# A change to a kernel

A Trainium2 kernel in raw Bass. Each change is traced through the code before it is run; then its result is given, and at the end why.

## The inputs

The reference program's inputs, by name, type and shape:

~~~text
L0_attn_x: float32 [4, 512, 128]
L0_attn_Wq: float32 [128, 1024]
L0_attn_Wk: float32 [128, 1024]
L0_attn_Wv: float32 [128, 1024]
L0_attn_Wo: float32 [1024, 128]
L0_attn_bo: float32 [128]
L0_ffn_gate_w: float32 [128, 8]
L0_ffn_gate_b: float32 [8]
L0_ffn_W1: float32 [8, 128, 512]
L0_ffn_b1: float32 [8, 512]
L0_ffn_W2: float32 [8, 512, 128]
L0_ffn_b2: float32 [8, 128]
L0_c: float32 [4, 128]
L0_wmod: float32 [128, 768]
L1_attn_Wq: float32 [128, 128]
L1_attn_bq: float32 [128]
L1_attn_Wkd: float32 [128, 64]
L1_attn_bkd: float32 [64]
L1_attn_Wku: float32 [32, 256]
L1_attn_bku: float32 [256]
L1_attn_Wo: float32 [128, 128]
L1_attn_bo: float32 [128]
L1_ffn_gate_w: float32 [8, 128]
L1_ffn_w1: float32 [8, 448, 128]
L1_ffn_w2: float32 [8, 128, 448]
L1_ffn_w3: float32 [8, 448, 128]
L1_c: float32 [4, 128]
L1_wmod: float32 [128, 768]
L2_attn_norm_w: float32 [128]
L2_attn_W_in: float32 [128, 192]
L2_attn_b_in: float32 [192]
L2_attn_W_x: float32 [64, 64]
L2_attn_b_x: float32 [64]
L2_attn_W_dt: float32 [64, 64]
L2_attn_b_dt: float32 [64]
L2_attn_W_out: float32 [64, 128]
L2_attn_b_out: float32 [128]
L2_ffn_gate_w: float32 [15, 128]
L2_ffn_fc1_w: float32 [15, 256, 128]
L2_ffn_fc1_b: float32 [15, 256]
L2_ffn_geglu_mult: float32 [15, 128]
L2_ffn_fc2_w: float32 [15, 128, 128]
L2_ffn_fc2_b: float32 [15, 128]
L2_ffn_s_fc1_w: float32 [512, 128]
L2_ffn_s_fc1_b: float32 [512]
L2_ffn_s_geglu_mult: float32 [256]
L2_ffn_s_fc2_w: float32 [128, 256]
L2_ffn_s_fc2_b: float32 [128]
L2_c: float32 [4, 128]
L2_wmod: float32 [128, 768]
L3_attn_Wq: float32 [128, 1024]
L3_attn_Wk: float32 [128, 1024]
L3_attn_Wv: float32 [128, 1024]
L3_attn_Wo: float32 [1024, 128]
L3_attn_bo: float32 [128]
L3_ffn_rms_w: float32 [128]
L3_ffn_gate_w: float32 [64, 128]
L3_ffn_w13: float32 [64, 128, 128]
L3_ffn_w2: float32 [64, 64, 128]
L3_ffn_sw_gate: float32 [128, 64]
L3_ffn_sw_up: float32 [128, 64]
L3_ffn_sw_down: float32 [64, 128]
L3_c: float32 [4, 128]
L3_wmod: float32 [128, 768]
~~~

## The kernel

This version passes the check below. Parts that the changes do not touch are left out, as marked.

~~~python
from contextlib import ExitStack, contextmanager
import concourse.bass as bass
from concourse import mybir
import numpy as np
ALU = mybir.AluOpType
ACT = mybir.ActivationFunctionType
F32 = mybir.dt.float32
F32R = mybir.dt.float32r
BF16 = mybir.dt.bfloat16
I32 = mybir.dt.int32
U32 = mybir.dt.uint32
AX_X = mybir.AxisListType.X
P = 128
B = 4
S = 512
Q = S // P
NT = B * Q
T = B * S
# ... lines 19 to 27 left out
        self.sem = sem
        self.base = 0
# ... lines 30 to 36 left out
def signal(core, name):
    if name not in core.signals:
        core.signals[name] = Signal(core.ctx.enter_context(core.nc.semaphore(name)))
    return core.signals[name]
def stage_ends(core, **totals):
    for name, total in totals.items():
        core.signals[name].base += total
def three_passes(pe, out, w_hi, w_lo, a_hi, a_lo, start=True):
    pe.matmul(out, w_hi, a_hi, start=start, stop=False, skip_group_check=True)
    pe.matmul(out, w_hi, a_lo, start=False, stop=False, skip_group_check=True)
    return pe.matmul(out, w_lo, a_hi, start=False, stop=True, skip_group_check=True)
def setup(core, x, ct, wmod):
    nc = core.nc
    sb = lambda name, shape, dt=F32: core.ctx.enter_context(nc.sbuf_tensor(name, shape, dt))
    core.x = sb("x_tok", [P, NT, P])
    core.h = sb("h_feat", [P, T])
    core.ident = sb("ident", [P, P])
    core.ident_bf = sb("ident_bf", [P, P], BF16)
    core.mask = sb("causal_mask", [P, P], BF16)
    core.gate_f = sb("gate_feat", [P, 2, LAYERS, B])
    core.own_tile = sb("own_tile", [P, S])
    core.ones = sb("ones", [P, P])
    core.ones_r = sb("ones_r", [P, P], F32R)
    core.shift = sb("shift", [P, LAYERS, 2, B])
    core.scale = sb("scale", [P, LAYERS, 2, B])
    core.gate = sb("gate", [P, LAYERS, 2, B, P])
    core.g_rows = nc.dram_tensor("g_rows", [17, T], F32).ap()
    core.zeros = sb("zeros", [P, 1024])
    core.slots_in = nc.dram_tensor("slots_in", [L3_SLOTS, P], F32).ap()
    core.slots_out = nc.dram_tensor("slots_out", [L3_SLOTS, P], F32).ap()
# ... lines 67 to 69 left out
    (loaded, consts, silu_c, mod_psum, mod_free, gate_step, gate_psum, by_act, by_dve) = (signal(core, n) for n in (
        "loaded", "consts", "silu_c", "mod_psum", "mod_free", "gate_step", "gate_psum", "gate_by_act", "gate_by_dve"))
    rows = [(l, k) for l in range(LAYERS) for k in range(2)]
    with ExitStack() as ctx:
        tmp = lambda name, shape, dt=F32: ctx.enter_context(nc.sbuf_tensor(name, shape, dt))
# ... lines 75 to 81 left out
        with nc.Block() as block:
            @block.sync
            def _(sp):
# ... lines 85 to 88 left out
                for k in range(ZERO_FILLS):
                    part = L3_SLOTS // ZERO_FILLS
                    sp.dma_start(core.slots_in[k * part:(k + 1) * part, :].rearrange("(p r) d -> p (r d)", p=P),
                                 core.zeros[:]).then_inc(zeroed.sem, 16)
                sp.wait_ge(*x_loaded(16))
            @block.gpsimd
            def _(pool):
                pool.memset(core.zeros[:], 0.0).then_inc(consts.sem, 1)
# ... lines 97 to 102 left out
                pool.affine_select(out=core.own_tile[:], in_=core.own_tile[:], compare_op=ALU.not_equal, fill=1.0,
                                   base=0, pattern=[[-1, Q], [0, P]], channel_multiplier=1).then_inc(consts.sem, 1)
                for m in (core.ident, core.ident_bf):
                    pool.affine_select(out=m[:], in_=m[:], compare_op=ALU.not_equal, fill=1.0, base=0,
                                       pattern=[[-1, P]], channel_multiplier=1).then_inc(consts.sem, 1)
                pool.affine_select(out=core.mask[:], in_=core.mask[:], compare_op=ALU.is_ge, fill=NEG, base=0,
                                   pattern=[[-1, P]], channel_multiplier=1).then_inc(consts.sem, 1)
            @block.scalar
            def _(act):
                act.wait_ge(*loaded(32))
                act.activation(sc[:], c_sb[:], ACT.Silu).then_inc(silu_c.sem, 1)
                for n, (l, k) in enumerate(rows):
                    if n % 2:
                        act.wait_ge(*gate_psum(n + 1))
                        act.copy(core.gate[:, l, k], gate_ps[:, n % 4]).then_inc(by_act.sem, 1)
# ... lines 118 to 136 left out
            def _(dve):
# ... lines 138 to 148 left out
                for half in range(2):
                    dve.tensor_copy(core.shift[:, :, half, :], mod_ps[:, 2 + 2 * half]).then_inc(mod_free.sem, 1)
# ... lines 151 to 156 left out
    stage_ends(core, loaded=32, x_loaded=16, consts=CONSTS, silu_c=1, mod_psum=1, mod_free=4, gate_step=4,
               gate_psum=2 * LAYERS, gate_by_act=LAYERS, gate_by_dve=LAYERS)
def layer_norm(core, layer, half):
# ... lines 160 to 163 left out
    with ExitStack() as ctx:
        tmp = lambda name, shape, dt=F32: ctx.enter_context(nc.sbuf_tensor(f"{name}_{layer}{half}", shape, dt))
# ... lines 166 to 176 left out
        with nc.Block() as block:
# ... lines 178 to 210 left out
            def _(act):
# ... lines 212 to 220 left out
                def modulate(b):
                    act.wait_ge(*tr(b + 1))
                    act.activation(core.h[:, b * S:(b + 1) * S], ps[:, b % 2, :], ACT.Identity,
                                   bias=core.shift[:, layer, half, b:b + 1],
                                   scale=core.scale[:, layer, half, b:b + 1]).then_inc(done.sem, 1)
# ... lines 226 to 243 left out
    stage_ends(core, ln_stats=B, ln_aggr=B, ln_var=B, ln_std=B, ln_rstd=B, ln_shift=B, ln_normed_dve=B,
# ... lines 245 to 247 left out
def values(core, name, source, w, bias, width):
    nc = core.nc
    loaded, vps, va, vd, v_ones = (signal(core, n) for n in ("loaded", "v_psum", "v_by_act", "v_by_dve", "v_ones"))
    w_cleared = signal(core, "w_cleared")
# ... lines 252 to 257 left out
    with ExitStack() as ctx:
        w_sb = ctx.enter_context(nc.sbuf_tensor(f"wv_{name}", [P, width], F32))
# ... lines 260 to 305 left out
    stage_ends(core, loaded=16 if bias is None else 32, v_psum=len(jobs), v_by_act=len(jobs) // 2,
             v_by_dve=len(jobs) // 2, v_ones=2,
             w_cleared=0 if bias is None else 1)
def values_by_parts(core, name, w, width):
    nc = core.nc
    loaded, vps, va, vd, w_high, w_split, h_high, h_split = (signal(core, n) for n in (
# ... lines 312 to 314 left out
    with ExitStack() as ctx:
        tmp = lambda n, dt=F32: ctx.enter_context(nc.sbuf_tensor(f"{n}_{name}", [P, width], dt))
        w_sb, w_hi, w_lo = tmp("wv"), tmp("wv_high", F32R), tmp("wv_low", F32R)
# ... lines 318 to 321 left out
        with nc.Block() as block:
# ... lines 323 to 326 left out
            def _(pe):
                for n, (t, c) in enumerate(jobs):
                    if t == 0:
                        pe.wait_ge(*w_split(c + 1))
# ... lines 331 to 335 left out
                    three_passes(pe, ps[:, n % 4, :], core.h_hi[:, at], core.h_lo[:, at], w_hi[:, columns(c)],
                                 w_lo[:, columns(c)]).then_inc(vps.sem, 1)
            @block.scalar
            def _(act):
                def high(b):
                    act.copy(core.h_hi[:, tokens(b)], core.h[:, tokens(b)]).then_inc(h_high.sem, 1)
                high(0)
                act.wait_ge(*loaded(16))
                for c in range(width // C):
                    act.copy(w_hi[:, columns(c)], w_sb[:, columns(c)]).then_inc(w_high.sem, 1)
                for n, (t, c) in enumerate(jobs):
                    if t % Q == 0 and c == 0 and t // Q + 1 < B:
                        high(t // Q + 1)
                    if n % 2:
                        act.wait_ge(*vps(n + 1))
                        act.copy(v[:, t, columns(c)], bank(n)).then_inc(va.sem, 1)
            @block.vector
            def _(dve):
# ... lines 354 to 358 left out
                for c in range(width // C):
                    dve.wait_ge(*w_high(c + 1))
                    dve.tensor_tensor(w_lo[:, columns(c)], w_sb[:, columns(c)], w_hi[:, columns(c)].bitcast(F32),
                                      ALU.subtract).then_inc(w_split.sem, 1)
                for n, (t, c) in enumerate(jobs):
                    if t % Q == 0 and c == 0 and t // Q + 1 < B:
                        low(t // Q + 1)
                    if n % 2 == 0:
                        dve.wait_ge(*vps(n + 1))
                        dve.tensor_copy(v[:, t, columns(c)], bank(n)).then_inc(vd.sem, 1)
    stage_ends(core, loaded=16, v_psum=len(jobs), v_by_act=len(jobs) // 2, v_by_dve=len(jobs) // 2,
               w1_high=width // C, w1_split=width // C, h_high=B, h_split=B)
def wide_attention(core, layer, causal, wq, wk, wo, bo):
    nc = core.nc
    G, DV, SCALE = 8, 64, 64 ** -0.5
# ... lines 374 to 386 stand in the diff
        psum = lambda name, shape: ctx.enter_context(nc.psum_tensor(f"{name}_{layer}", shape, F32))
        wq_s, wk_s = tmp("wq_slot", [P, 2, P]), tmp("wk_slot", [P, 2, P])
        w_hi, w_lo = tmp("w_high", [P, 2, 2, P], F32R), tmp("w_low", [P, 2, 2, P], F32R)
        wo_sb, bo_sb, bog = tmp("wo_sb", [P, G, P]), tmp("bo_sb", [P, P]), tmp("bo_gated", [P, P])
        q_st, q_b = tmp("q_parts", [P, QR, S], F32R), tmp("q_parts_b", [P, QR, S], F32R)
        k_a, k_b = tmp("k_parts_a", [P, 4, S], F32R), tmp("k_parts_b", [P, 4, S], F32R)
        pt = tmp("probs_t", [P, 4, Q, S])
# ... lines 394 to 407 stand in the diff
        in_batch = lambda g: g % G
        keys = lambda i: (i + 1) * P if causal else S
        seen = lambda i: slice(i * P if causal else 0, S)
        half = lambda j: slice(j % 2 * 64, j % 2 * 64 + 64)
        other = lambda j: half(j + 1)
        max_rows = lambda j: slice(other(j).start, other(j).start + Q)
        turned = s_ps[0:Q, 1, 0:P]
        with nc.Block() as block:
            @block.sync
            def _(sp):
# ... lines 418 to 430 stand in the diff
                    s = g % 2
                    pool.wait_ge(*wslot[s](32 * (g // 2) + 32))
                    if g >= 2:
                        pool.wait_ge(*k_full(g - 1))
                    for m, w in enumerate((wq_s, wk_s)):
                        last = pool.tensor_tensor(w_hi[:, s, m, :], w[:, s, :], core.zeros[:, 0:P], ALU.add)
                    last.then_inc(w_high.sem, 1)
                    pool.wait_ge(*w_high(g + 1))
                    for m, w in enumerate((wq_s, wk_s)):
                        last = pool.tensor_tensor(w_lo[:, s, m, :], w[:, s, :], w_hi[:, s, m, :].bitcast(F32),
                                                  ALU.subtract)
                    last.then_inc(w_split.sem, 1)
                def select(j):
                    pool.wait_ge(*probs((j + 1) * Q))
                    pool.tensor_tensor(tick[:], core.zeros[:, 0:1], core.zeros[:, 0:1], ALU.add)
                    for i in range(Q):
                        own = pt[:, j % 4, i, i * P:(i + 1) * P]
                        last = pool.affine_select(out=own, in_=own, compare_op=ALU.is_ge, fill=0.0, base=0,
                                                  pattern=[[1, P]], channel_multiplier=-1)
                    last.then_inc(masked.sem, 1)
                    pool.wait_ge(*masked(j + 1))
                def sum_keys(j):
                    a, out = pt[:, j % 4], key_sums(j)
                    if j >= 4:
                        pool.wait_ge(*z_full(j // 2 - 1))
                    n = j * (Z_STEPS - 1)
                    if causal:
                        pool.tensor_copy(out[:, 0:P], a[:, 0, 0:P]).then_inc(z_step.sem, 1)
                        n += 1
                    else:
                        pool.wait_ge(*probs(j * Q + 2))
                    pool.tensor_tensor(out[:, seen(1)], a[:, 0, seen(1)], a[:, 1, seen(1)], ALU.add).then_inc(z_step.sem, 1)
                    for c in range(2, Q):
                        n += 1
                        pool.wait_ge(*z_step(n))
                        if not causal:
                            pool.wait_ge(*probs(j * Q + c + 1))
                        last = pool.tensor_tensor(out[:, seen(c)], out[:, seen(c)], a[:, c, seen(c)], ALU.add)\
# ... lines 469 to 487 stand in the diff
                    if b:
                        pool.wait_ge(*x_biased(b))
                    pool.tensor_tensor(bog[:], bo_sb[:], core.gate[:, layer, 0, b, :], ALU.mult).then_inc(bo_gated.sem, 1)
                    pool.wait_ge(*bo_gated(b + 1))
                    xb = core.x[:, Q * b:Q * b + Q, :]
                    pool.tensor_tensor(xb, xb, bog[:].unsqueeze(1).broadcast_to([P, Q, P]), ALU.add)\
                        .then_inc(x_biased.sem, 1)
                for j in range(NJ + 1):
# ... lines 496 to 502 left out
            def _(pe):
                def project(g, m, made):
                    s, tokens = g % 2, slice(batch(g) * S, batch(g) * S + S)
                    if m == 0:
                        pe.wait_ge(*w_split(g + 1))
                    if made is not None:
                        pe.wait_ge(*made)
                    three_passes(pe, qk_ps[:], w_hi[:, s, m, :], w_lo[:, s, m, :], core.h_hi[:, tokens],
                                 core.h_lo[:, tokens]).then_inc((k_full if m else q_full).sem, 1)
                def scores(j, i):
# ... lines 513 to 515 left out
                    if i == 1 and j:
                        pe.wait_ge(*max_placed(j))
                    if j or i >= 2:
                        pe.wait_ge(*neg_max(j * Q + i - 1))
                    mm = pe.matmul(s_ps[:, i % 2, 0:keys(i)], q_st[:, j % QR, i * P:(i + 1) * P], k_a[:, j % 4, 0:keys(i)],
                                   start=True, stop=True)
                    if causal:
                        mm = pe.matmul(s_ps[:, i % 2, i * P:(i + 1) * P], core.ident_bf[:], core.mask[:], start=False,
                                       stop=True, skip_group_check=True)
# ... lines 525 to 531 stand in the diff
                    into = p_ps[:, i % 2, seen(i)]
                    pe.matmul(into, k_a[:, j % 4, i * P:(i + 1) * P], q_st[:, j % QR, seen(i)], start=True, stop=False)
                    if i == 0:
                        pe.wait_ge(*k_made(j + 1))
                        pe.wait_ge(*max_placed(j + 1))
                    pe.matmul(into, k_b[:, j % 4, i * P:(i + 1) * P], q_b[:, j % QR, seen(i)], start=False, stop=True)\
                      .then_inc(probs_full.sem, 1)
                def times_v(g, c):
                    if c == 0:
                        pe.wait_ge(*ctx_made(g))
                    pe.wait_ge(*(masked(2 * g + 2) if causal else probs((2 * g + 1) * Q + c + 1)))
                    for h in range(2):
                        j = 2 * g + h
                        f = (in_batch(g) * 2 + h) * DV
                        mm = pe.matmul(o_ps[half(h), seen(c)], core.v[:, batch(g) * Q + c, f:f + DV], pt[:, j % 4, c, seen(c)],
                                       start=c == 0, stop=c == Q - 1, skip_group_check=True)
                    if c == Q - 1:
# ... lines 549 to 565 stand in the diff
                        pe.wait_ge(*y_gated(batch(g)))
                    for q in range(Q):
                        mm = pe.matmul(y_ps[:, q * P:(q + 1) * P], ctx_t[:, q * P:(q + 1) * P], wo_sb[:, in_batch(g), :],
                                       start=in_batch(g) == 0 and q == 0, stop=in_batch(g) == G - 1,
                                       skip_group_check=True)
                    mm.then_inc(y_full.sem, 1)
                def window(j):
                    g = (j - 3) // 2
                    has_v = j >= 3 and g < NG
                    chunk = 0 if j % 2 else 2
                    has_t = 1 <= j <= NJ
                    if j < NJ:
# ... lines 578 to 591 stand in the diff
                        scores(j, 2)
                    if has_v:
# ... lines 594 to 601 stand in the diff
                        scores_t(j - 1, 3)
                    if j % 2:
                        if j >= 5:
                            project_out((j - 5) // 2)
                        if (j + 3) // 2 < NG:
                            project((j + 3) // 2, 0, k_made(j + 3))
                    elif j // 2 + 1 < NG:
                        project(j // 2 + 1, 1, q_made(j + 4))
# ... lines 610 to 613 left out
                for j in range(NJ + 4):
                    window(j)
            @block.scalar
            def _(act):
                def high_of_q(j):
                    if j % 2 == 0:
                        act.wait_ge(*q_full(j // 2 + 1))
                    act.mul(q_b[half(j), j % QR, :], qk_ps[half(j), :], SCALE)
                    act.mul(q_st[half(j), j % QR, :], qk_ps[half(j), :], SCALE).then_inc(q_high.sem, 1)
                def high_of_k(j, rows):
                    if j % 2 == 0:
                        act.wait_ge(*k_full(j // 2 + 1))
                    return act.copy(k_a[rows(j), j % 4, :], qk_ps[half(j), :])
                def exps(j, i):
                    act.wait_ge(*probs_full(j * Q + i + 1))
                    if i == 0 and j >= 4:
# ... lines 630 to 642 stand in the diff
                        for h in (2 * t, 2 * t + 1):
                            if j % 2 == 0:
                                high_of_q(h)
                            else:
# ... lines 647 to 665 stand in the diff
                def low_of_q(j):
                    dve.wait_ge(*q_high(j + 1))
                    dve.scalar_tensor_tensor(q_st[other(j), j % QR, :], qk_ps[half(j), :], SCALE,
                                             q_st[half(j), j % QR, :].bitcast(F32), ALU.mult, ALU.subtract)\
                       .then_inc(q_made.sem, 1)
                def low_of_k(j):
                    dve.wait_ge(*k_high(j + 1))
                    dve.tensor_tensor(k_b[half(j), j % 4, :], qk_ps[half(j), :], k_a[half(j), j % 4, :].bitcast(F32),
                                      ALU.subtract).then_inc(k_made.sem, 1)
                def maxima(j, i):
                    dve.wait_ge(*s_full(j * Q + i + 1))
                    dve.tensor_reduce(nm[:, j % 2, i:i + 1], s_ps[:, i % 2, 0:keys(i)], AX_X, ALU.max, negate=True)\
                       .then_inc(neg_max.sem, 1)
                def place_max(j):
                    dve.wait_ge(*max_turned(j + 1))
                    tiles = lambda a: a.rearrange("p (t c) -> p t c", t=Q)
                    dve.tensor_tensor(tiles(q_b[max_rows(j), j % QR, :]), turned.unsqueeze(1).broadcast_to([Q, Q, P]),
# ... lines 683 to 691 stand in the diff
                    dve.tensor_tensor(ctx_t[:], o_ps[:], rzb, ALU.mult).then_inc(ctx_made.sem, 1)
                def add_to_x(b):
                    dve.wait_ge(*y_full(G * (b + 1)))
                    dve.wait_ge(*ctx_made(min(G * (b + 1) + 1, NG)))
                    dve.tensor_tensor(yg, y_ps[:].rearrange("p (q d) -> p q d", q=Q),
                                      core.gate[:, layer, 0, b, :].unsqueeze(1).broadcast_to([P, Q, P]), ALU.mult)\
                       .then_inc(y_gated.sem, 1)
                    dve.wait_ge(*y_gated(b + 1))
                    dve.wait_ge(*x_biased(b + 1))
                    xb = core.x[:, Q * b:Q * b + Q, :]
                    dve.tensor_tensor(xb, xb, yg, ALU.add).then_inc(x_added.sem, 1)
                def window(j):
                    t, g = j // 2 + 1, (j - 4) // 2
# ... lines 705 to 710 stand in the diff
                        if j < NJ:
# ... lines 712 to 719 stand in the diff
                for h in range(2):
                    low_of_q(h)
                for h in range(2):
                    low_of_k(h)
                for j in range(NJ + 4):
                    window(j)
                add_to_x(B - 1)
# ... lines 727 to 733 stand in the diff
    nc = core.nc
    hpg = HEADS // groups
    Q_STEP = 4
    hv = hpg * dv
    split8 = minus is not None
    KK = wk.shape[1]
    NG = B * groups
    (loaded, out_scaled, x_biased, q_full, k_full, q_plain, k_plain, q_high, k_high, q_made, k_made, s_full,
     neg_max, diag_made, probs_full, probs, o_full, sums_inverse, ctx_ready, ctx_t_full, ctx_turned, y_full, x_added,
     q_cleared) = (signal(core, n) for n in (
         "loaded", "out_scaled", "x_biased", "q_full", "k_full", "q_plain", "k_plain", "q_high", "k_high", "q_made",
         "k_made", "s_full", "neg_max", "diag_made", "probs_full", "probs", "o_full", "sums_inverse", "ctx_ready",
         "ctx_t_full", "ctx_turned", "y_full", "x_added", "q_cleared"))
    wslot = [signal(core, "weights_slot0"), signal(core, "weights_slot1")]
    loads = 16 * (5 if split8 else 2)
    rows_cleared = signal(core, "rows_cleared")
    masked, b_cleared, max_turned, max_placed = (signal(core, n) for n in (
        "masked", "b_cleared", "max_turned", "max_placed"))
    w_high, w_split = signal(core, "w_high"), signal(core, "w_split")
    clears = (KK < P) + 2 * (hv < P)
    with ExitStack() as ctx:
        tmp = lambda name, shape, dt=F32: ctx.enter_context(nc.sbuf_tensor(f"{name}_{layer}", shape, dt))
        psum = lambda name, shape: ctx.enter_context(nc.psum_tensor(f"{name}_{layer}", shape, F32))
        wq_s = tmp("wq_slot", [P, 2, P])
        wk_s = tmp("wk_slot", [P, 2, P])
        if not split8:
            w_hi, w_lo = tmp("w_high", [P, 2, 2, P], F32R), tmp("w_low", [P, 2, 2, P], F32R)
# ... lines 761 to 768 left out
        bog = tmp("bo_gated", [P, B, P])
# ... lines 770 to 778 left out
        nm = tmp("neg_max", [P, 2, Q])
# ... lines 780 to 788 left out
        batch = lambda g: g // groups
        in_batch = lambda g: g % groups
# ... lines 791 to 793 left out
        half = lambda h: slice(h % 2 * 64, h % 2 * 64 + 64)
        other = lambda h: half(h + 1)
# ... lines 796 to 799 left out
        with nc.Block() as block:
            @block.sync
            def _(sp):
                sp.dma_start(wo_sb[:], wo.rearrange("g f n -> f g n")).then_inc(loaded.sem, 16)
                sp.dma_start(bo_sb[:], bo.broadcast_to([P, P])).then_inc(loaded.sem, 16)
# ... lines 805 to 808 left out
                def load(g, s):
                    sp.dma_start(wq_s[:, s, :], wq[in_batch(g), :, :]).then_inc(wslot[s].sem, 16)
                    sp.dma_start(wk_s[0:KK, s, :], wk[in_batch(g), :, :]).then_inc(wslot[s].sem, 16)
                if KK < P:
                    sp.wait_ge(*rows_cleared(1))
                load(0, 0)
                load(1, 1)
                with sp.Fori(1, NG // 2) as i:
                    for s in range(2):
                        sp.wait_ge(*(k_full if split8 else w_split)(2 * (i - 1) + s + 1))
                        load(2 * i + s, s)
            @block.gpsimd
            def _(pool):
                def split(g, s):
                    pool.wait_ge(*wslot[s](32 * (g // 2) + 32))
                    if not (isinstance(g, int) and g < 2):
                        pool.wait_ge(*k_full(g - 2 + 1))
                    for m, w in enumerate((wq_s, wk_s)):
                        last = pool.tensor_tensor(w_hi[:, s, m, :], w[:, s, :], core.zeros[:, 0:P], ALU.add)
                    last.then_inc(w_high.sem, 1)
                    pool.wait_ge(*w_high(g + 1))
                    for m, w in enumerate((wq_s, wk_s)):
                        last = pool.tensor_tensor(w_lo[:, s, m, :], w[:, s, :], w_hi[:, s, m, :].bitcast(F32),
                                                  ALU.subtract)
                    last.then_inc(w_split.sem, 1)
# ... lines 834 to 842 left out
                if KK < P:
                    pool.memset(wk_s[:], 0.0).then_inc(rows_cleared.sem, 1)
# ... lines 845 to 850 left out
                for b in range(B):
                    pool.tensor_tensor(wog[0:hv, b], wo_sb[:],
                                       core.gate[0:hv, layer, 0, b, :].unsqueeze(1).broadcast_to([hv, groups, P]),
# ... lines 854 to 858 left out
                for b in range(B):
                    xb = core.x[:, Q * b:Q * b + Q, :]
                    pool.tensor_tensor(xb, xb, bog[:, b, :].unsqueeze(1).broadcast_to([P, Q, P]), ALU.add)\
                        .then_inc(x_biased.sem, 1)
                if causal or not split8:
                    def select(g, h, i):
                        n = (g * hpg + h) * Q + i
                        pool.wait_ge(*probs(n + 1))
# ... lines 867 to 869 left out
                        pool.affine_select(out=own, in_=own, compare_op=ALU.is_ge, fill=0.0, base=0, pattern=[[1, P]],
                                           channel_multiplier=-1).then_inc(masked.sem, 1)
# ... lines 872 to 884 left out
            def _(pe):
# ... lines 886 to 891 left out
                def project_q(g, s, turned):
                    pe.wait_ge(*(wslot[s](32 * (g // 2) + 32) if split8 else w_split(g + 1)))
                    if turned is not None:
                        pe.wait_ge(*turned)
                    project(turn_ps[:], 0, wq_s, core.h, g, s).then_inc(q_full.sem, 1)
                def project_k(g, s, added):
                    if added is not None:
                        pe.wait_ge(*added)
                    project(add_ps[:], 1, wk_s, k_source, g, s).then_inc(k_full.sem, 1)
                def scores(g, s, h, i):
# ... lines 902 to 905 left out
                    if not (among_first(g, h, 1) and i < 2):
                        pe.wait_ge(*neg_max(n - 1))
# ... lines 908 to 914 left out
                def scores_t(g, s, h, i):
                    j = g * hpg + h
                    if not (among_first(g, h, 1) and i < 2):
                        pe.wait_ge(*probs(j * Q + i - 1))
# ... lines 919 to 923 left out
                    if i == 0:
                        pe.wait_ge(*(diag_made((j + 1) * Q) if split8 else max_placed(j + 1)))
# ... lines 926 to 932 left out
                    mm.then_inc(probs_full.sem, 1)
                def turn_max(g, h):
                    pe.wait_ge(*neg_max((g * hpg + h + 1) * Q))
                    pe.matmul(turned_max(h), nm[:, h % 2, :], core.ident[:].rearrange("p (a c) -> p a c", a=Q),
                              start=True, stop=True).then_inc(max_turned.sem, 1)
                def times_v(g, h, i):
                    j = g * hpg + h
                    pe.wait_ge(*(masked(j * Q + i + 1) if causal else probs((j + 1) * Q)))
# ... lines 941 to 948 left out
                    if i == Q - 1:
                        mm.then_inc(o_full.sem, 1)
# ... lines 951 to 957 left out
                def project_out(g, left):
# ... lines 959 to 963 left out
                    mm.then_inc(y_full.sem, 1)
# ... lines 965 to 1021 left out
            def _(act):
                def high_of_q(g, s, h):
                    if h == 0:
                        act.wait_ge(*q_full(g + 1))
                    if split8 and h == 0:
                        act.activation(q_f[:], turn_ps[:], ACT.Identity, scale=q_scale,
                                       bias=qb_s[:, bass.ds(in_batch(g), 1)]).then_inc(q_plain.sem, 1)
# ... lines 1029 to 1045 left out
                def exps(g, h, i):
                    n = (g * hpg + h) * Q + i
                    act.wait_ge(*probs_full(n + 1))
                    act.activation(pt[:, h % 2, i, seen_by(i)], p_ps[:, i % 2, seen_by(i)], ACT.Exp)\
                        .then_inc(probs.sem, 1)
# ... lines 1051 to 1187 left out
    stage_ends(core, loaded=loads, weights_slot0=16 * NG, weights_slot1=16 * NG, out_scaled=2 * B, x_biased=B,
               q_full=NG, k_full=NG, q_plain=NG if split8 else 0, k_plain=NG if split8 else 0,
# ... lines 1190 to 1195 left out
               max_turned=0 if split8 else heads,
               max_placed=0 if split8 else heads,
               w_high=0 if split8 else NG, w_split=0 if split8 else NG)
def route(core, layer, E, gate_w, gate_b, kind, source=None, chosen=None, weights=None):
    nc = core.nc
    K = 3 if kind == "renormed" else 2
    loaded, full, step, to_exp, exped, iotas = (signal(core, n) for n in
                                                ("loaded", "logits_full", "dve_step", "to_exp", "exped", "iotas"))
    g_cleared = signal(core, "g_cleared")
    counts = {}
    with ExitStack() as ctx:
        tmp = lambda name, shape, dt=F32: ctx.enter_context(nc.sbuf_tensor(f"{name}_r{layer}", shape, dt))
# ... lines 1208 to 1225 left out
        with nc.Block() as block:
# ... lines 1227 to 1252 left out
            def _(dve):
# ... lines 1254 to 1259 left out
                exps = 0
# ... lines 1261 to 1338 left out
    stage_ends(core, loaded=16 if gate_b is None else 32, logits_full=1, dve_step=counts["step"], to_exp=counts["exps"],
             exped=counts["exps"], g_cleared=2 if chosen is None else 0, iotas=2 if kind == "renormed" else 1)
class ExpertWeights:
    def __init__(self, core, ctx, layer, w1, w2, mult=None):
        tmp = lambda name, shape, dt=F32: ctx.enter_context(core.nc.sbuf_tensor(f"{name}_e{layer}", shape, dt))
        self.w1, self.w2, self.mult, self.zeros = w1, w2, mult, core.zeros
# ... lines 1345 to 1354 left out
    def load(self, sp, e, s):
        sp.dma_start(self.w1_s[:, s, :], self.w1[e, :, :]).then_inc(self.slot[s].sem, 16)
        sp.dma_start(self.w2_s[:, s, :], self.w2[e, :, :]).then_inc(self.slot[s].sem, 16)
        if self.mult is not None:
            sp.dma_start(self.mu_s[:, s, :], self.mult[e, :, :]).then_inc(self.slot[s].sem, 16)
# ... lines 1360 to 1372 left out
def gate_rows(core, layer, E, b2):
    nc = core.nc
    loaded, turned, g_copied, g_stored = (signal(core, n) for n in ("loaded", "g_turned", "g_copied", "g_stored"))
# ... lines 1376 to 1398 left out
    stage_ends(core, loaded=0 if b2 is None else 16, g_turned=B, g_copied=B, g_stored=16)
def experts(core, layer, E, FR, FB, func, weights, b1=None, biased=True):
# ... lines 1401 to 1407 left out
        signal(core, n) for n in (
         "h_high", "h_split", "up_full", "activated", "product_made", "weighed", "a_high", "a_made", "down_done",
         "y_copied", "y_turned"))
# ... lines 1411 to 1415 left out
    with ExitStack() as ctx:
        tmp = lambda name, shape, dt=F32: ctx.enter_context(nc.sbuf_tensor(f"{name}_e{layer}", shape, dt))
# ... lines 1418 to 1437 left out
        with nc.Block() as block:
            @block.sync
            def _(sp):
# ... lines 1441 to 1444 left out
                def load_token_weights(e, s, k):
                    if old(e, 2):
                        sp.wait_ge(*weighed((e - 2) * U + (k + 1) * U // 2))
                    half = slice(k * T // 2, (k + 1) * T // 2)
# ... lines 1449 to 1616 left out
    stage_ends(core, h_high=B, h_split=B, up_full=units, activated=units, product_made=units if glu else 0,
               weighed=units, a_high=units, a_made=units, down_done=units, w1_high=E, w1_split=E,
               w2_scaled=E if weights.mult is not None else 0, w2_high=E, w2_split=E, y_copied=B, y_turned=B,
               weights_slot0=16 * loads * ((E + 1) // 2), weights_slot1=16 * loads * (E // 2),
# ... lines 1621 to 1625 left out
    loaded, full, gelu, lat = (signal(core, n) for n in ("loaded", "lat_psum", "lat_gelu", "lat_made"))
# ... lines 1627 to 1663 left out
    stage_ends(core, loaded=32, lat_psum=B, lat_gelu=B, lat_made=B, lat_rest_set=2)
def rms_norm(core, name, layer, half, eps, w, out_tok, out_feat):
    nc = core.nc
    names = ("loaded", "squared", "sq_summed", "rms_step", "rms_root", "h_turned", "h_scaled", "n_turned", "n_made")
    (loaded, squared, summed, step, root, h_turned, h_scaled, n_turned, n_made) = (signal(core, n) for n in names)
    with ExitStack() as ctx:
        tmp = lambda nm, shape, dt=F32: ctx.enter_context(nc.sbuf_tensor(f"{nm}_{name}", shape, dt))
# ... lines 1671 to 1676 left out
        s_ps = ctx.enter_context(nc.psum_tensor(f"rms_s_{name}", [P, NT], F32))
# ... lines 1678 to 1738 left out
    stage_ends(core, loaded=16, squared=B, sq_summed=1, rms_step=2 + B, rms_root=1, h_turned=B, h_scaled=B, n_turned=B,
             n_made=B)
# ... lines 1741 to 1745 left out
    (loaded, p_full, uz_made, sg_made, ud_full, ut_made, dt_made, step, y_made, out_full, out_added, cleared) = (
        signal(core, n) for n in names)
    with ExitStack() as ctx:
        tmp = lambda nm, shape, dt=F32: ctx.enter_context(nc.sbuf_tensor(f"gs_{nm}", shape, dt))
# ... lines 1750 to 1840 left out
    stage_ends(core, loaded=128, gs_cleared=4, p_full=B, uz_made=B, sg_made=B, ud_full=B, ut_made=B, dt_made=B, scan_step=3 * B,
             y_made=B, out_full=B, out_added=B)
def dispatch(core, hot, ws, idx_f, slot, tokens):
# ... lines 1844 to 1847 left out
    E = L3_E
    counts = {}
    with ExitStack() as ctx:
        tmp = lambda name, shape, dt=F32: ctx.enter_context(nc.sbuf_tensor(f"d_{name}", shape, dt))
# ... lines 1852 to 1854 left out
        before = tmp("before", [P, NT, E], BF16)
# ... lines 1856 to 1860 left out
        with nc.Block() as block:
            @block.gpsimd
            def _(pool):
                pool.memset(ones[:], 1.0).then_inc(tri_set.sem, 1)
                pool.wait_ge(*tri_set(1))
                pool.affine_select(out=tri[:], in_=ones[:], compare_op=ALU.is_gt, fill=0.0, base=0, pattern=[[1, P]],
                                   channel_multiplier=-1).then_inc(tri_set.sem, 1)
# ... lines 1868 to 1914 left out
    stage_ends(core, dve_step=counts["step"], tri_set=2, m_set=1, r_set=NT, pos_full=1, slot_set=1, scattered=32 * NT,
             slots_zeroed=16 * ZERO_FILLS)
def slot_experts(core, rms_w, w13, w2, y_next):
    nc = core.nc
    G = 4
# ... lines 1920 to 1923 left out
    (loaded, xb_turned, xt_made, gu_full, silu_made, hh_made, yb_full, yb_copied) = (signal(core, n) for n in names)
# ... lines 1925 to 1932 left out
        tmp = lambda name, shape, dt=F32: ctx.enter_context(nc.sbuf_tensor(f"se_{name}", shape, dt))
# ... lines 1934 to 2048 left out
    stage_ends(core, loaded=16, hh_cleared=1, y_cleared=1,
             xb_turned=NW, xt_made=NW, gu_full=NW, silu_made=NW, hh_made=NW, yb_full=NW, yb_copied=NW,
             ring_slot0=12 * NW, ring_slot1=12 * NW, ring_slot2=12 * NW, ring_slot3=12 * NW,
             stored_even=8 * NW, stored_odd=8 * NW)
def combine(core, xn, ws, slot, y, w_gate, w_up, w_down):
# ... lines 2054 to 2056 left out
    (loaded, gu_full, silu_made, hh_made, shared_full, step) = (signal(core, n) for n in names)
    gathered = [signal(core, f"gathered{b}") for b in range(B)]
    with ExitStack() as ctx:
        tmp = lambda name, shape, dt=F32: ctx.enter_context(nc.sbuf_tensor(f"cm_{name}", shape, dt))
# ... lines 2061 to 2065 left out
        sh = ctx.enter_context(nc.psum_tensor("cm_sh", [P, B, S], F32))
        with nc.Block() as block:
# ... lines 2068 to 2103 left out
            def _(dve):
# ... lines 2105 to 2111 left out
                for b in range(B):
                    dve.wait_ge(*shared_full(b + 1))
                    dve.wait_ge(*gathered[b](16 * 2 * Q))
                    for k in range(2):
                        for q in range(Q):
                            t = b * Q + q
                            base = sh[:, b, q * P:(q + 1) * P] if k == 0 else acc[:, t, :]
# ... lines 2119 to 2302 left out
~~~

## The check

Each version is built for the chip and then run in the instruction-level simulator with its race detector on. The run must end, and the outputs must be finite and agree with the reference within bounds. A version can fail by a data race, a semaphore race, a deadlock, NaN or inf, wrong values, a read of memory that it has not written, or a refusal by the build. The simulator fills memory that was never written with NaN and refuses most reads of bytes that still belong to an earlier tile.

## Change 1, to the kernel above

~~~diff
--- before.py
+++ after.py
@@ -374,13 +374,13 @@
     NG, NJ = B * G, B * HEADS
     QR = 5
     (loaded, x_biased, bo_gated, q_full, k_full, q_high, k_high, q_made, k_made, s_full, neg_max, max_turned, max_placed,
-     probs_full, probs, masked, z_step, z_summed, z_full, z_inverse, z_spread, z_copied, o_full, ctx_made, y_full, y_gated, x_added,
+     probs_full, probs, masked, z_step, z_summed, z_full, z_inverse, z_spread, o_full, ctx_made, y_full, y_gated, x_added,
      w_high, w_split, cleared) = (signal(core, n) for n in (
          "loaded", "x_biased", "bo_gated", "q_full", "k_full", "q_high", "k_high", "q_made", "k_made", "s_full", "neg_max",
-         "max_turned", "max_placed", "probs_full", "probs", "masked", "z_step", "z_summed", "z_full", "z_inverse", "z_spread", "z_copied", "o_full",
+         "max_turned", "max_placed", "probs_full", "probs", "masked", "z_step", "z_summed", "z_full", "z_inverse", "z_spread", "o_full",
          "ctx_made", "y_full", "y_gated", "x_added", "w_high", "w_split", "b_cleared"))
     wslot = [signal(core, "weights_slot0"), signal(core, "weights_slot1")]
-    CLEARS = 9
+    CLEARS = 8
     Z_STEPS = Q if causal else Q - 1
     with ExitStack() as ctx:
         tmp = lambda name, shape, dt=F32: ctx.enter_context(nc.sbuf_tensor(f"{name}_{layer}", shape, dt))
@@ -394,14 +394,14 @@
         zs = tmp("key_sums", [P, 2, S])
         rz = tmp("z_inverse", [P, P])
         to_rows = tmp("z_to_rows", [P, 2, 32])
-        nm = tmp("neg_max", [P, 2, Q])
+        nm = tmp("neg_max", [P, 2, Q], F32R)
+        ident_r = tmp("ident_r", [P, P], F32R)
         tick = tmp("tick", [P, 1])
         ctx_t = tmp("ctx_t", [P, S])
-        yg = core.h[:, 2 * S:3 * S].rearrange("p (q d) -> p q d", q=Q)
+        yg = core.h[:, 3 * S:4 * S].rearrange("p (q d) -> p q d", q=Q)
         rzb = core.h[:, 2 * S:3 * S]
-        more_sums = core.h[:, 0:S], core.h[:, 3 * S:4 * S]
+        more_sums = core.h[:, 0:S], core.h[:, S:2 * S]
         key_sums = lambda j: zs[:, j % 2, :] if j % 4 < 2 else more_sums[j % 2]
-        spread = core.h[:, S:2 * S].rearrange("p (q d) -> p q d", q=Q)
         s_ps, p_ps = psum("s_ps", [P, 2, S]), psum("p_ps", [P, 2, S])
         qk_ps, o_ps, z_ps, y_ps = (psum(n, [P, S]) for n in ("qk_ps", "o_ps", "z_ps", "ya_ps"))
         batch = lambda g: g // G
@@ -418,13 +418,24 @@
                 def load(g):
                     sp.dma_start(wq_s[:, g % 2, :], wq[in_batch(g), :, :]).then_inc(wslot[g % 2].sem, 16)
                     sp.dma_start(wk_s[:, g % 2, :], wk[in_batch(g), :, :]).then_inc(wslot[g % 2].sem, 16)
+                def spread_totals(g):
+                    sp.wait_ge(*z_inverse(g + 1))
+                    if g:
+                        sp.wait_ge(*ctx_made(g))
+                    for c in range(Q):
+                        for h in range(2):
+                            row = 32 * c + 16 * h
+                            sp.dma_start(rzb[half(h), c * P:(c + 1) * P], rz[row:row + 1, :].unsqueeze(1).broadcast_to([1, DV, P]))\
+                              .then_inc(z_spread.sem, 16)
                 load(0)
                 load(1)
                 sp.dma_start(wo_sb[:], wo.rearrange("g f n -> f g n")).then_inc(loaded.sem, 16)
                 sp.dma_start(bo_sb[:], bo.broadcast_to([P, P])).then_inc(loaded.sem, 16)
-                for g in range(2, NG):
-                    sp.wait_ge(*w_split(g - 1))
-                    load(g)
+                for g in range(NG):
+                    if g + 2 < NG:
+                        sp.wait_ge(*w_split(g + 1))
+                        load(g + 2)
+                    spread_totals(g)
             @block.gpsimd
             def _(pool):
                 def split(g):
@@ -469,19 +480,15 @@
                                    .then_inc((z_step if c < Q - 1 else z_summed).sem, 1)
                 split(0)
                 split(1)
-                pool.memset(spread, 0.0).then_inc(cleared.sem, 1)
+                pool.tensor_tensor(ident_r[:], core.ident[:], core.zeros[:, 0:P], ALU.add).then_inc(cleared.sem, 1)
                 pool.memset(to_rows[:], 0.0).then_inc(cleared.sem, 1)
                 pool.wait_ge(*cleared(2))
-                pool.affine_select(out=spread.rearrange("p q (h d) -> p q h d", h=2),
-                                   in_=spread.rearrange("p q (h d) -> p q h d", h=2), compare_op=ALU.not_equal, fill=1.0,
-                                   base=0, pattern=[[-32, Q], [-16, 2], [0, DV]], channel_multiplier=1)\
-                    .then_inc(cleared.sem, 1)
                 for h in range(2):
                     pool.memset(to_rows[:, h, h * 16:h * 16 + 16], 1.0).then_inc(cleared.sem, 1)
                 for m in (q_b, k_b):
                     pool.memset(m[:].bitcast(F32), 0.0).then_inc(cleared.sem, 1)
                 for h in range(2):
-                    pool.wait_ge(*cleared(7 + h))
+                    pool.wait_ge(*cleared(6 + h))
                     pool.memset(k_b[max_rows(h), h::2, :].bitcast(F32), 1.0).then_inc(cleared.sem, 1)
                 pool.wait_ge(*loaded(32))
                 for b in range(B):
@@ -525,7 +532,7 @@
                     mm.then_inc(s_full.sem, 1)
                 def turn_max(j):
                     pe.wait_ge(*neg_max((j + 1) * Q))
-                    pe.matmul(turned, nm[:, j % 2, :], core.ident[:], start=True, stop=True).then_inc(max_turned.sem, 1)
+                    pe.matmul(turned, nm[:, j % 2, :], ident_r[:], start=True, stop=True).then_inc(max_turned.sem, 1)
                 def scores_t(j, i):
                     if j or i >= 2:
                         pe.wait_ge(*probs(j * Q + i - 1))
@@ -549,17 +556,12 @@
                         mm.then_inc(o_full.sem, 1)
                 def totals(g):
                     pe.wait_ge(*z_summed(2 * g + 2))
-                    pe.wait_ge(*ctx_made(g))
+                    pe.wait_ge(*z_inverse(g))
                     for h in range(2):
                         for c in range(Q):
                             mm = pe.matmul(z_ps[32 * c:32 * c + 32, 0:P], to_rows[:, h, :], key_sums(2 * g + h)[:, c * P:(c + 1) * P],
                                            start=h == 0, stop=h == 1, tile_position=(0, 32 * c), skip_group_check=True)
                     mm.then_inc(z_full.sem, 1)
-                def spread_totals(g):
-                    pe.wait_ge(*z_inverse(g + 1))
-                    for c in range(Q):
-                        mm = pe.matmul(z_ps[:, c * P:(c + 1) * P], spread[:, c, :], rz[:], start=True, stop=True)
-                    mm.then_inc(z_spread.sem, 1)
                 def project_out(g):
                     pe.wait_ge(*ctx_made(g + 1))
                     if in_batch(g) == 0:
@@ -578,14 +580,14 @@
                         scores(j, 0)
                     if has_t:
                         turn_max(j - 1)
+                    if has_v and chunk:
+                        totals(g)
                     if has_v:
                         times_v(g, chunk)
                     if has_t:
                         scores_t(j - 1, 0)
                     if j < NJ:
                         scores(j, 1)
-                    if has_v and chunk:
-                        totals(g)
                     if has_t:
                         scores_t(j - 1, 1)
                     if j < NJ:
@@ -594,8 +596,6 @@
                         times_v(g, chunk + 1)
                     if has_t:
                         scores_t(j - 1, 2)
-                    if has_v and chunk:
-                        spread_totals(g)
                     if j < NJ:
                         scores(j, 3)
                     if has_t:
@@ -630,13 +630,6 @@
                         act.wait_ge(*o_full((j - 4) // 2 + 1))
                         act.wait_ge(*z_summed(j - 3))
                     act.activation(pt[:, j % 4, i, seen(i)], p_ps[:, i % 2, seen(i)], ACT.Exp).then_inc(probs.sem, 1)
-                def copy_totals(g):
-                    act.wait_ge(*z_spread(g + 1))
-                    if g:
-                        act.wait_ge(*ctx_made(g))
-                    if in_batch(g) == 1 and batch(g):
-                        act.wait_ge(*x_added(batch(g)))
-                    act.copy(rzb, z_ps[:]).then_inc(z_copied.sem, 1)
                 def window(j):
                     t = j // 2 + 1
                     if t < NG and j < NJ:
@@ -647,19 +640,15 @@
                                 high_of_k(h, half)
                                 high_of_k(h, other).then_inc(k_high.sem, 1)
                     if 1 <= j <= NJ:
-                        for i in range(3):
+                        for i in range(Q):
                             exps(j - 1, i)
-                    if j % 2 == 0 and 4 <= j < 2 * NG + 4:
-                        copy_totals((j - 4) // 2)
-                    if 1 <= j <= NJ:
-                        exps(j - 1, 3)
                 act.wait_ge(*cleared(CLEARS))
                 for h in range(2):
                     high_of_q(h)
                 for h in range(2):
                     high_of_k(h, half)
                     high_of_k(h, other).then_inc(k_high.sem, 1)
-                for j in range(NJ + 4):
+                for j in range(NJ + 1):
                     window(j)
             @block.vector
             def _(dve):
@@ -683,9 +672,11 @@
                                       tiles(core.own_tile[0:Q, :]), ALU.mult).then_inc(max_placed.sem, 1)
                 def invert(g):
                     dve.wait_ge(*z_full(g + 1))
+                    if g:
+                        dve.wait_ge(*z_spread(128 * g))
                     dve.reciprocal(rz[:], z_ps[:, 0:P]).then_inc(z_inverse.sem, 1)
                 def normalise(g):
-                    dve.wait_ge(*z_copied(g + 1))
+                    dve.wait_ge(*z_spread(128 * (g + 1)))
                     dve.wait_ge(*o_full(g + 1))
                     if g:
                         dve.wait_ge(*y_full(g))
@@ -705,6 +696,8 @@
                     ends = j % 2 == 0 and 0 <= g < NG
                     if 1 <= j <= NJ:
                         place_max(j - 1)
+                    if ends:
+                        invert(g)
                     for i in range(Q):
                         if i == 3 and ends:
                             normalise(g)
@@ -712,8 +705,6 @@
                             maxima(j, i)
                         if j < NJ and t < NG and i in (1, 2):
                             (low_of_k if j % 2 else low_of_q)(2 * t + i - 1)
-                        if i == 0 and ends:
-                            invert(g)
                     if j % 2 == 0 and j >= 6 and ((j - 6) // 2) % G == G - 1:
                         add_to_x(((j - 6) // 2) // G)
                 dve.wait_ge(*cleared(CLEARS))
@@ -727,7 +718,7 @@
     stage_ends(core, loaded=32, weights_slot0=16 * NG, weights_slot1=16 * NG, x_biased=B, bo_gated=B, q_full=NG, k_full=NG,
                q_high=NJ, k_high=NJ, q_made=NJ, k_made=NJ, s_full=NJ * Q, neg_max=NJ * Q, max_turned=NJ, max_placed=NJ,
                probs_full=NJ * Q, probs=NJ * Q, masked=NJ if causal else 0, z_step=NJ * (Z_STEPS - 1), z_summed=NJ, z_full=NG,
-               z_inverse=NG, z_spread=NG, z_copied=NG, o_full=NG, ctx_made=NG, y_full=NG, y_gated=B, x_added=B, w_high=NG, w_split=NG,
+               z_inverse=NG, z_spread=128 * NG, o_full=NG, ctx_made=NG, y_full=NG, y_gated=B, x_added=B, w_high=NG, w_split=NG,
                b_cleared=CLEARS)
 def attention(core, layer, groups, dv, causal, k_source, wq, wk, wo, bo, q_bias=None, k_bias=None, minus=None,
               q_scale=1.0, k_scale=1.0):
~~~

### Trace

Step 1. Hunks in order.
- Header: signal `z_copied` goes and `CLEARS` becomes 8.
- Buffers: `nm` becomes F32R, `ident_r` [P, P] F32R is new, `yg` moves to `core.h` columns 3S:4S, `more_sums[1]` moves to S:2S, and `spread` goes.
- sync: `spread_totals(g)` is new, eight DMAs from `rz` into `rzb`, `z_spread` +16 each. The load loop now runs over all g, with `load(g + 2)` and then `spread_totals(g)` in each trip.
- gpsimd: the `spread` memset and its select go, `ident_r` is written, and the wait becomes `cleared(6 + h)`.
- PE: `turn_max` uses `ident_r`, `totals` waits on `z_inverse(g)`, PE's `spread_totals` goes, and `totals` moves ahead of `times_v`.
- scalar: `copy_totals` goes, and the windows stop at NJ + 1.
- vector: `invert` waits on `z_spread(128 * g)`, `normalise` on `z_spread(128 * (g + 1))`, and `invert` moves ahead of the maxima.
- `stage_ends`: `z_spread=128 * NG`.

Step 2. Count of `cleared`. `ident_r` gives 1, `to_rows` 2, the two strips of ones 4, `q_b` and `k_b` 6, and the two `max_rows` memsets 8. The first `max_rows` memset waits for 6, so the whole `k_b` memset has completed; the second waits for 7. `CLEARS = 8` agrees, and `b_cleared=CLEARS` advances the base by as much.

Step 3. Who writes `ident_r` before `turn_max(0)` reads it? Pool writes it, with increment 1 of `cleared`. PE waits `neg_max((j + 1) * Q)`; DVE makes those maxima only after `dve.wait_ge(*cleared(CLEARS))`. The chain orders the write before the read. Both operands of the matmul are F32R, and each was written under that name. The rounding of `nm` shifts one query's scores alike in numerator and total, and the maximum already lands in F32R `q_b`, so values stay sound. Whether the builder accepts an F32R output of `tensor_reduce` is not printed; it is a max, so nothing is summed at low precision.

Step 4. Values and regions of the spread. `to_rows[:, h, h * 16:h * 16 + 16]` is one, so `z_ps` rows 32c + 16h to 32c + 16h + 15 hold head h's totals for token tile c. The DMA takes `row = 32 * c + 16 * h` and writes `rzb[half(h), c * P:(c + 1) * P]`: for c = 3, h = 1, row 112 goes to partitions 64 to 127, columns 384 to 511. That is the right row. The source repeats a row with a zero step; the Trainium skill's DMA page lets a source repeat, and partition dim 0 has a count of 1. `rzb` (2S:3S), `yg` (3S:4S) and the two `more_sums` (0:S, S:2S) no longer overlap, so the lost wait on `x_added` guarded nothing that remains.

Step 5. Semaphore `z_spread`. Eight DMAs of 16 make 128 per group. `spread_totals(g + 1)` starts after `z_inverse(g + 2)`, and `invert(g + 1)` comes after `dve.wait_ge(*z_spread(128 * (g + 1)))`, so increments of two groups never mix and each wait is for a full count. That same wait protects `rz` from being overwritten under a DMA. `rzb` is protected by `sp.wait_ge(*ctx_made(g))`.

Step 6. `z_ps` now has one writer, `totals(g)`, and one reader, `invert(g)`. `pe.wait_ge(*z_inverse(g))` holds group g's matmuls until group g - 1 has been read, so the bank is never touched by both at once.

Step 7. Do the sync queue's waits fit the order in which PE needs the loads? The queue is one stream, and a wait on it delays everything behind it. The old loop waited only on `w_split(g - 1)`. The new stream, by hand:
- `load(0)`, `load(1)`, the `wo` and `bo` loads.
- g = 0: wait `w_split(1)`, `load(2)`, then `spread_totals(0)`, which first does `sp.wait_ge(*z_inverse(g + 1))`, that is `z_inverse(1)`.
- g = 1: wait `w_split(2)`, `load(3)`, then `spread_totals(1)`.
So `load(3)` is not issued until `z_inverse` reaches 1.

Step 8. When does `z_inverse` reach 1? Only `invert(0)` increments it, after `dve.wait_ge(*z_full(g + 1))`, that is `z_full(1)`. PE's `totals(0)` gives that. In PE's `window(j)`, `g = (j - 3) // 2`, `has_v` needs j >= 3, and `chunk` is 2 for even j. At j = 3, g = 0 but chunk = 0, so `if has_v and chunk:` is false. At j = 4, g = (4 - 3) // 2 = 0 and chunk = 2, so `totals(0)` is issued in window 4.

Step 9. What does PE need before window 4? At the end of odd windows stands `if (j + 3) // 2 < NG: project((j + 3) // 2, 0, k_made(j + 3))`, with NG = B * G = 32.
- j = 1: `project(2, 0, ...)`, waiting `w_split(3)`. Pool's `split(2)` waits `wslot[0](64)`, met by `load(2)`, already issued. This passes.
- j = 3: `project(3, 0, k_made(6))`. With m == 0 it does `pe.wait_ge(*w_split(g + 1))`, that is `w_split(4)`. Pool's `split(3)` waits `wslot[1](32 * (3 // 2) + 32)` = 64. `load(1)` gives 32 of those, and only `load(3)` can give the other 32.

Step 10. The ring closes: PE in window 3 waits `w_split(4)`; Pool's `split(3)` waits for `load(3)`; sync stands ahead of `load(3)` at `z_inverse(1)`; DVE's `invert(0)` waits `z_full(1)`; and that comes from `totals(0)` in window 4, behind PE's blocked wait. Could left-out lines break it? Lines 496 to 502 are Pool's loop; wherever it calls `split(3)`, the slot wait is the same. Lines 610 to 613 precede PE's windows; `project(3, 0, ...)` is printed inside window 3 regardless. The printed edges suffice, and no timing changes them.

Step 11. Remaining places. Scalar's shorter range loses nothing, since `exps` ends at j = NJ and `copy_totals` was all that ran later. Moving `totals` up within window 4 does not create the ring: from its old place it would still follow window 3. Moving `invert` ahead of the maxima adds a wait on `z_full(g + 1)`, but PE's `totals` stands before the scores that need this window's later maxima; it needs `z_summed(2 * g + 2)`, from probabilities two windows earlier.

Step 12. Weighing. Buffers, counts and totals hold together; the F32R reduce and the shape of the broadcast DMA are small doubts at build time. The ring in step 10 is certain on every schedule and is met in the first batch, at window 3, before any output is written. The forecast is a deadlock: the sync queue holds back the weights of group 3 until a result that PE can produce only after using them.

Verdict before the run: it deadlocks (chance of passing: 3 in 100).

### Result

The version deadlocked.

~~~text
DeadlockException: Deadlock detected!
simulate(): machine quiescent with 24 timeline(s) still parked — deadlock:
  core 0 I-1059: parked on SemWait { wait: SyncWait { sync_type: semaphore, id: 157, ant_name: Some("weights_slot1"), wait_mode: sem_ge_imm, wait_value: Some(64), wait_reg: None }, receive_overhead_ns: 8 }
  core 0 I-1949: parked on SemWait { wait: SyncWait { sync_type: semaphore, id: 154, ant_name: Some("w_split"), wait_mode: sem_ge_imm, wait_value: Some(4), wait_reg: None }, receive_overhead_ns: 12 }
  core 0 I-4799: parked on SemWait { wait: SyncWait { sync_type: semaphore, id: 130, ant_name: Some("q_full"), wait_mode: sem_ge_imm, wait_value: Some(4), wait_reg: None }, receive_overhead_ns: 8 }
  core 0 I-5791: parked on SemWait { wait: SyncWait { sync_type: semaphore, id: 138, ant_name: Some("max_turned"), wait_mode: sem_ge_imm, wait_value: Some(4), wait_reg: None }, receive_overhead_ns: 7 }
[cut]
~~~

## Trying a fix

Step 10 found this ring. The message shows its `weights_slot1` wait for 64 and `w_split` wait for 4; the parked `q_full` and `max_turned` waits for 4 follow from PE's stop. Sync must issue `load(g + 3)` before `spread_totals(g)`.

~~~diff
--- before.py
+++ after.py
@@ -432,8 +432,10 @@
                 sp.dma_start(wo_sb[:], wo.rearrange("g f n -> f g n")).then_inc(loaded.sem, 16)
                 sp.dma_start(bo_sb[:], bo.broadcast_to([P, P])).then_inc(loaded.sem, 16)
+                sp.wait_ge(*w_split(1))
+                load(2)
                 for g in range(NG):
-                    if g + 2 < NG:
-                        sp.wait_ge(*w_split(g + 1))
-                        load(g + 2)
+                    if g + 3 < NG:
+                        sp.wait_ge(*w_split(g + 2))
+                        load(g + 3)
                     spread_totals(g)
             @block.gpsimd
~~~

PE needs group g's weights in window 2g - 3, and `totals(g - 4)` stands in window 2g - 4, so the last spread now ahead of `load(g)` can finish first. Each load still waits for the split of its slot's previous group, and every group is loaded once. The new wait before `spread_totals(g)` is `w_split(g + 2)`, which PE itself needs in window 2g - 1. What remains is a fault hidden so far: the broadcast DMA or the F32R values. Chance of passing: 80 in 100.

The patched version passed the check.

The run confirms that the ring is gone and that no second fault in the broadcast DMA or the F32R values shows in the check; the patched version was not run on a chip. The patch cures the fault and keeps the whole change. It gives up no part of it, though `load(g + 3)` still stands behind `spread_totals(g - 1)`, so loads remain tied to the spreads. The argument for the patch also rests on the left-out lines 496 to 502, where Pool's loop places `split` and `sum_keys`; for those the passing run is the only evidence.

## Why change 1 failed

The rule comes from the code: an in-order stream cannot pass an unmet wait, so every wait put ahead of a load becomes a condition of that load. Before the change the loads waited only on `w_split(g - 1)`, and PE and ACT spread the totals, so no late result stood on the sync queue. The Trainium skill's page on debugging hangs names unsatisfiable semaphore waits as a cause, so a chip would hang too (not run).

The trace in hindsight. The forecast was right, and steps 7 to 10 decided it; their numbers recount. Step 10 lists `invert(0)` in the ring; the parked `max_turned` wait for 4 is that of `place_max(3)`, just ahead of it on DVE, and its `turn_max(3)` is also in PE's window 4, so the ring holds. Step 10 named the left-out Pool loop; I-1059 confirms the wait it relied on. The patched version keeps the F32R `nm` and the broadcast DMA, so the doubts of steps 3 and 4 are settled for the check, not for the chip.

To carry over. When DMAs that wait on a late result are added to a queue that also issues prefetch loads, check by hand, for the first trips and for a general one, that every load the consumer needs before producing that result is issued ahead of the new wait.
